# A change to a kernel

A Trainium2 kernel in raw Bass. Each change is traced through the code before it is run; then its result is given, and at the end why.

## The inputs

From the reference program:

~~~python
kernel_name = 'mk_adaln_d1_jaxref_r4_345ef3'
~~~

The reference program's inputs, by name, type and shape:

~~~text
L0_attn_x: float32 [16, 512, 256]
L0_attn_w_qkv: float32 [256, 768]
L0_attn_w_proj: float32 [256, 256]
L0_attn_b_proj: float32 [256]
L0_ffn_router_weight: float32 [16, 256]
L0_ffn_router_bias: float32 [16]
L0_ffn_w_gate: float32 [16, 128, 256]
L0_ffn_w_up: float32 [16, 128, 256]
L0_ffn_w_down: float32 [16, 256, 128]
L0_c: float32 [16, 256]
L0_wmod: float32 [256, 1536]
~~~

## The kernel

This version passes the check below. Parts that the changes do not touch are left out, as marked.

~~~python
from contextlib import ExitStack
import numpy as np
import concourse.bass as bass
from concourse import mybir
ALU = mybir.AluOpType
ACT = mybir.ActivationFunctionType
F32 = mybir.dt.float32
F32R = mybir.dt.float32r
BF16 = mybir.dt.bfloat16
AX_X = mybir.AxisListType.X
P = 128
BATCH, SEQ, DIM = 16, 512, 256
HEADS, HD = 16, 16
EXPERTS, INNER = 16, 128
GROUPS, TOP_GROUPS, TOP_K = 4, 2, 4
ROUTED_SCALE = 2.5
EPS = 1e-5
TILES = SEQ // P
KC = DIM // P
PAIRS = HEADS // 2
STRIP = 64
MROW = 48
OG = 4
SCALE = HD ** -0.5
NEG = -1e9
S_FILLS = 7
T_FILLS = 3
KT_AT = {0: 0, 1: SEQ, 3: SEQ + 3 * P, 2: 2 * SEQ}
PROBS = 2 * SEQ + 2 * P
ROUTER_STEPS = 36
EXPERT_W = 2 * KC * INNER + DIM
PRODUCTS = ((0, 0), (0, 1), (1, 0))
HALF = SEQ // 2
UNITS = 2 * EXPERTS
IN_TAIL = 12
class Signal:
    def __init__(self, sem, per):
        self.sem, self.per = sem, per
    def at(self, b, k):
        return b * self.per + k
def wait(eng, signal, b, k):
    value = signal.at(b, k)
    if isinstance(value, int) and value <= 0:
        return
    eng.wait_ge(signal.sem, value)
def wait_apart(eng, signal, b, k, passed):
    wait(eng, signal, b, k)
    eng.sem_inc(passed.sem, 1)
def build(nc, x, wqkv, wproj, bproj, rw, rbias, wex, ct, wmod, cosq, sinq, tril_bias, ident, pick, out):
    with ExitStack() as ctx:
        def sb(name, shape, dt=F32):
            return ctx.enter_context(nc.sbuf_tensor(name, shape, dt))
        def ps(name, shape):
            return ctx.enter_context(nc.psum_tensor(name, shape, F32))
        def signal(name, per):
            return Signal(ctx.enter_context(nc.semaphore(name)), per)
# ... lines 57 to 59 left out
        w_part = [sb(n, [P, EXPERTS, EXPERT_W], F32R) for n in ("w_high", "w_low")]
# ... lines 61 to 65 left out
        pick_r = sb("pick_r", [2 * EXPERTS, EXPERTS], F32R)
# ... lines 67 to 75 left out
        QT = sb("QT", [P, PAIRS, SEQ], F32R)
        KT = sb("KT", [P, PAIRS, SEQ], F32R)
        V = sb("V", [P, TILES, HEADS, HD + 1])
        probs = sb("probs", [P, 2, PROBS])
        OT = sb("OT", [P, HEADS // OG, SEQ])
# ... lines 81 to 86 left out
        mt = sb("mt", [P, TILES, P])
        cT = sb("cT", [2 * EXPERTS, SEQ], F32R)
        modA = sb("modA", [P, 4])
        modB = sb("modB", [P, 4])
# ... lines 91 to 95 left out
        before = sb("before", [P, TILES * GROUPS * GROUPS])
# ... lines 97 to 100 left out
        QS, KS = stacks[:, 0], stacks[:, 1]
# ... lines 102 to 105 left out
        R = work[:, :, :].rearrange("p s n -> p (s n)").rearrange("p (i n) -> p i n", i=16)
        w_mod = [flat[:, 0:6 * DIM], OT[:, :, :].rearrange("p g n -> p (g n)")[:, 0:6 * DIM]]
        c_sb, c_e, c_d, c_r, c_s = (flat[:, 6 * DIM + i * 32:6 * DIM + i * 32 + 32] for i in range(5))
        gfin = flat[0:BATCH, 6 * DIM + 160:9 * DIM + 160].rearrange("p (t n) -> p t n", t=3)
        g16, sg16 = work[0:BATCH, 0, :], work[0:BATCH, 1, :]
        b16 = o_tok[0:BATCH, 0, :]
        stage = [t[:, :, :].rearrange("p t d -> p (t d)")[:, 0:EXPERT_W] for t in (x1, x1_prev)]
        ps_s = ps("ps_s", [P, 2, SEQ])
        ps_t = ps("ps_t", [P, 2, SEQ])
        ps_o = ps("ps_o", [P, SEQ])
        ps_g = ps("ps_g", [P, SEQ])
        ps_y = ps("ps_y", [P, SEQ])
        ps_c = ps("ps_c", [P, SEQ])
        gate_dram = nc.dram_tensor("gate_dram", (BATCH, 3, DIM), F32).ap()
        weights_in = signal("weights_in", 0)
        consts_in = signal("consts_in", 0)
        mod_in = signal("mod_in", 0)
        expert_in = [signal(f"expert_in{i}", 0) for i in range(2)]
        w_high_done = signal("w_high_done", 0)
        w_low_done = signal("w_low_done", 0)
        setup_v = signal("setup_v", 0)
        o_cleared = signal("o_cleared", 0)
# ... lines 128 to 132 left out
        xres_loaded = signal("xres_loaded", 16)
        prev_copied = signal("prev_copied", 16)
        gates_loaded = signal("gates_loaded", 32)
        gateb_loaded = signal("gateb_loaded", 16)
        stored = signal("stored", 32)
        consts_set = signal("consts_set", 3)
        s_filled = signal("s_filled", PAIRS * S_FILLS)
        t_filled = signal("t_filled", HEADS * T_FILLS)
        pv_done = signal("pv_done", HEADS)
        g_done, u_done, c_done = (signal(n, UNITS) for n in ("g_done", "u_done", "c_done"))
        d_done = signal("d_done", UNITS)
        h1_tr = signal("h1_tr", KC)
        o_tr = signal("o_tr", TILES)
        qkv_done = signal("qkv_done", TILES)
        on_tr = signal("on_tr", 2)
        proj_done = signal("proj_done", 2)
        h2_tr = signal("h2_tr", KC)
        logits_done = signal("logits_done", 1)
        c_tr = signal("c_tr", 1)
        stack_tr = signal("stack_tr", 4 * TILES)
        exp_done = signal("exp_done", HEADS * T_FILLS)
        ot_ready = signal("ot_ready", HEADS // OG)
        tanh_done = signal("tanh_done", UNITS)
        a_high_done = signal("a_high_done", UNITS)
        a_low_done = signal("a_low_done", UNITS)
        h2_high = signal("h2_high", KC)
        h2_low = signal("h2_low", KC)
        h1_ready = signal("h1_ready", KC)
        rounded = signal("rounded", 2 * TILES)
        v_ready = signal("v_ready", TILES)
        on_ready = signal("on_ready", 2)
        stack_ready = signal("stack_ready", 4 * TILES)
        h2_ready = signal("h2_ready", KC)
        rexp_done = signal("rexp_done", 1)
        ct_ready = signal("ct_ready", 1)
        s_used = signal("s_used", PAIRS * S_FILLS)
        m_high = signal("m_high", PAIRS)
        m_ready = signal("m_ready", PAIRS)
        gt_done, gu_done, a_ready = (signal(n, UNITS) for n in ("gt_done", "gu_done", "a_ready"))
        ln1 = signal("ln1", 4)
        ln2 = signal("ln2", 4)
        mod_a = signal("mod_a", 1)
        mod_b = signal("mod_b", 1)
        linv = signal("linv", TILES)
        o_tok_ready = signal("o_tok_ready", TILES)
        roped = signal("roped", TILES)
        low_ready = signal("low_ready", TILES)
        ga_mul = signal("ga_mul", 2)
# ... lines 181 to 191 left out
        LAST = BATCH - 1
        def every_batch(eng, first, middle, last):
            first(0)
            with eng.Fori(1, LAST) as b:
                middle(b)
            last(LAST)
        block = ctx.enter_context(nc.Block())
        def after_pair(p):
            first = (5 * p + 1) // 2
            return list(range(first, (5 * p + 6) // 2))
        assert [u for p in range(PAIRS) for u in after_pair(p)] == list(range(UNITS - IN_TAIL))
        @block.sync
        def _(sp):
            def dram_x(b):
                return x[b].rearrange("(t p) d -> p t d", p=P)
            def gate_rows(b, lo, hi):
                src = gate_dram[b, lo:hi, :]
                return bass.AP(src.tensor, src.offset, [[0, P], [DIM, hi - lo], [1, DIM]]) if isinstance(b, int) \
                    else gate_dram[bass.ds(b, 1), lo:hi, :].broadcast_to([P, hi - lo, DIM])
            sp.dma_start(x_in[:], dram_x(0)).then_inc(x_loaded.sem, 16)
            sp.dma_start(c_sb, ct).then_inc(mod_in.sem, 16)
            for c in range(KC):
                sp.dma_start(w_mod[c], wmod[:, c, :]).then_inc(mod_in.sem, 16)
            sp.dma_start(b16, bproj.broadcast_to([BATCH, DIM])).then_inc(mod_in.sem, 16)
            sp.dma_start(idn[:], ident).then_inc(consts_in.sem, 16)
            sp.dma_start(cos_t[:], cosq).then_inc(consts_in.sem, 16)
            sp.dma_start(sin_t[:], sinq).then_inc(consts_in.sem, 16)
            sp.dma_start(mask[:], tril_bias).then_inc(consts_in.sem, 16)
            sp.dma_start(pick_f[:], pick).then_inc(consts_in.sem, 16)
            sp.dma_start(rb[:], rbias.broadcast_to([P, EXPERTS])).then_inc(consts_in.sem, 16)
            sp.dma_start(w_qkv[:], wqkv).then_inc(weights_in.sem, 16)
            sp.dma_start(w_proj[:], wproj).then_inc(weights_in.sem, 16)
# ... lines 224 to 233 left out
            def set_aside(b):
                wait(sp, x1_ready, b, 2)
                wait(sp, ln2, b, 4)
                wait(sp, stored, b - 1, 32)
                sp.dma_start(x1_prev[:], x1[:]).then_inc(prev_copied.sem, 16)
                wait(sp, y_ready, b - 1, 2)
                sp.dma_start(gate_b[:], gate_rows(b, 1, 2).rearrange("p o d -> p (o d)")).then_inc(gateb_loaded.sem, 16)
            def store(b):
                dst = out[b].rearrange("(t p) d -> p t d", p=P)
                for f in range(2):
                    wait(sp, out_ready, b, f + 1)
                    sp.dma_start(dst[:, 2 * f:2 * f + 2, :], x1_prev[:, 2 * f:2 * f + 2, :]).then_inc(stored.sem, 16)
# ... lines 246 to 262 left out
            store(LAST)
            sp.wait_ge(stored.sem, 32 * BATCH)
        @block.tensor
        def _(pe):
            mm = nc.tensor.matmul
            def fill_s(b, p, k):
                f = p * S_FILLS + k
                wait(pe, s_used, b, f - 1)
                bank = ps_s[:, f % 2, :]
                if k == S_FILLS - 1:
                    wait(pe, m_ready, b, p + 1)
                    for t in range(TILES):
                        ins = nc.tensor.transpose(bank[:, t * P:(t + 1) * P], mt[:, t, :], idn[:])
                else:
                    r0 = STRIP * (k // 3)
                    for qt, at, n in (((3, 0, SEQ),), ((2, 0, 3 * P),), ((0, 0, 2 * P), (1, 2 * P, 2 * P)))[k % 3]:
                        ins = mm(bank[:, at:at + n], QT[r0:r0 + MROW, p, qt * P:(qt + 1) * P],
                                 KT[r0:r0 + MROW, p, 0:n], start=True, stop=True)
                ins.then_inc(s_filled.sem, 1)
            def fill_t(b, h, k):
                f = h * T_FILLS + k
                if k == 0 and h % 2 == 0:
                    wait(pe, s_used, b, (h // 2 + 1) * S_FILLS)
                wait(pe, exp_done, b, f - 1)
                if f < 2:
                    wait(pe, ct_ready, b - 1, 1)
                bank = ps_t[:, f % 2, :]
                r0, p = STRIP * (h % 2), h // 2
                for kt, at, q0 in (((0, 0, 0),), ((3, 2 * P, 2 * P), (1, 0, P)), ((2, 0, 2 * P),))[k]:
                    ins = mm(bank[:, at:at + SEQ - q0], KT[r0:r0 + STRIP, p, kt * P:(kt + 1) * P],
                             QT[r0:r0 + STRIP, p, q0:SEQ], start=True, stop=True)
                ins.then_inc(t_filled.sem, 1)
            def values(b, h):
# ... lines 296 to 302 left out
                for kt in range(TILES):
                    n = SEQ - kt * P
                    ins = mm(ps_o[r0:r0 + HD + 1, kt * P:SEQ], V[:, kt, h, :], probs[:, h % 2, KT_AT[kt]:KT_AT[kt] + n],
                             start=kt == 0, stop=kt == TILES - 1)
                ins.then_inc(pv_done.sem, 1)
            def gate_or_up(b, u, which):
                e, t0 = u % EXPERTS, HALF * (u // EXPERTS)
                n = 0
                for c in range(KC):
                    w0 = (KC * which + c) * INNER
                    for a, x_ in PRODUCTS:
                        n += 1
                        ins = mm(ps_g[:, which * HALF:(which + 1) * HALF], w_part[a][:, e, w0:w0 + INNER],
                                 h2_part[x_][:, c, t0:t0 + HALF], start=n == 1, stop=n == KC * len(PRODUCTS))
                ins.then_inc((g_done, u_done)[which].sem, 1)
            def gate(b, u):
                if u == 0:
                    wait(pe, h2_low, b, KC)
                wait(pe, gu_done, b, u)
                gate_or_up(b, u, 0)
            def up(b, u):
                wait(pe, tanh_done, b, u + 1)
                wait(pe, gt_done, b, u + 1)
                gate_or_up(b, u, 1)
            def weight(b, u):
                if u == 0:
                    wait(pe, ct_ready, b, 1)
                wait(pe, a_ready, b, u)
                t0 = HALF * (u // EXPERTS)
                mm(ps_c[:, 0:HALF], pick_r[:, u % EXPERTS:u % EXPERTS + 1].broadcast_to([2 * EXPERTS, P]),
                   cT[:, t0:t0 + HALF], start=True, stop=True).then_inc(c_done.sem, 1)
            def down(b, u):
                e = u % EXPERTS
                wait(pe, a_low_done, b, u + 1)
                if e == 0:
                    if u:
                        wait(pe, y_ready, b, 1)
                    else:
                        wait(pe, y_ready, b - 1, 2)
                for t in range(2):
                    for n, (a, w) in enumerate(PRODUCTS):
                        ins = mm(ps_y[:, t * DIM:(t + 1) * DIM], a_part[a][:, u % 2, t * P:(t + 1) * P],
                                 w_part[w][:, e, 2 * KC * INNER:EXPERT_W], start=e == 0 and t == 0 and n == 0,
                                 stop=e == EXPERTS - 1 and n == len(PRODUCTS) - 1, skip_group_check=True)
                ins.then_inc(d_done.sem, 1)
            def unit(b, u):
                gate(b, u)
                up(b, u)
                weight(b, u)
                if u:
                    down(b, u - 1)
            def attention(b, moe):
                m = b - 1
                wait(pe, stack_ready, b, 4 * TILES)
                for k in range(S_FILLS):
                    fill_s(b, 0, k)
                for p in range(PAIRS):
                    h0, h1, more = 2 * p, 2 * p + 1, p + 1 < PAIRS
                    u = after_pair(p)
                    if more:
                        fill_s(b, p + 1, 0)
                    fill_t(b, h0, 0)
                    if moe:
                        gate(m, u[0])
                    if more:
                        fill_s(b, p + 1, 1)
                    fill_t(b, h0, 1)
                    if moe:
                        up(m, u[0])
                    if more:
                        fill_s(b, p + 1, 2)
                    fill_t(b, h0, 2)
                    if more:
                        fill_s(b, p + 1, 3)
                    if moe:
                        weight(m, u[0])
                        if u[0]:
                            down(m, u[0] - 1)
                    if more:
                        fill_s(b, p + 1, 4)
                    if p:
                        values(b, h0 - 1)
                    if more:
                        fill_s(b, p + 1, 5)
                    fill_t(b, h1, 0)
                    if moe:
                        gate(m, u[1])
                    fill_t(b, h1, 1)
                    if moe:
                        up(m, u[1])
                    fill_t(b, h1, 2)
                    if moe:
                        weight(m, u[1])
                        down(m, u[1] - 1)
                    if more:
                        fill_s(b, p + 1, 6)
                    values(b, h0)
                    if moe:
                        for v in u[2:]:
                            unit(m, v)
                values(b, HEADS - 1)
            def h1_transposes(b):
                wait(pe, ln1, b, 4)
                for c in range(KC):
                    bank = ps_s[:, c, :]
                    for t in range(TILES):
                        ins = nc.tensor.transpose(bank[:, t * P:(t + 1) * P], x_in[:, t, c * P:(c + 1) * P], idn[:])
                    ins.then_inc(h1_tr.sem, 1)
            def qkv(b, t):
                if t == 0:
                    wait(pe, h1_ready, b, KC)
                wait(pe, roped, b, t)
                wait(pe, v_ready, b, t)
                hT = [h1T[:, c, t * P:(t + 1) * P] for c in range(KC)]
                for c in range(KC):
                    mm(ps_s[:, 0, :], hT[c], w_qkv[:, c, 0:2 * DIM], start=c == 0, stop=c == KC - 1)
                at = (t % 2) * DIM
                for c in range(KC):
                    ins = mm(ps_s[:, 1, at:at + DIM], hT[c], w_qkv[:, c, 2 * DIM:3 * DIM], start=c == 0, stop=c == KC - 1)
                ins.then_inc(qkv_done.sem, 1)
            def stack(b, t):
# ... lines 424 to 437 left out
            def o_transposes(b, t):
                if t == 0:
                    wait(pe, ot_ready, b, HEADS // OG)
                if t:
                    wait(pe, o_tok_ready, b, t)
                for g in range(HEADS // OG):
                    ins = nc.tensor.transpose(ps_o[:, g * P:(g + 1) * P], OT[:, g, t * P:(t + 1) * P], idn[:])
                ins.then_inc(o_tr.sem, 1)
            def on_transposes(b, f):
                wait(pe, o_tok_ready, b, TILES)
                if f:
                    wait(pe, x1_ready, b, 1)
                for t in (2 * f, 2 * f + 1):
                    for c in range(KC):
                        at = (t % 2) * DIM + c * P
                        ins = nc.tensor.transpose(ps_o[:, at:at + P], o_tok[:, t, c * P:(c + 1) * P], idn[:])
                    if t % 2:
                        ins.then_inc(on_tr.sem, 1)
            def project(b, f):
                wait(pe, on_ready, b, f + 1)
                for t in (2 * f, 2 * f + 1):
                    for c in range(KC):
                        ins = mm(ps_o[:, (t % 2) * DIM:(t % 2 + 1) * DIM], onT[:, c, t * P:(t + 1) * P],
                                 w_proj[:, c, :], start=c == 0, stop=c == KC - 1)
                ins.then_inc(proj_done.sem, 1)
            def h2_transposes(b, c):
                if c == 0:
                    wait(pe, ln2, b, 4)
                wait(pe, h2_ready, b, c)
                for t in range(TILES):
                    ins = nc.tensor.transpose(ps_o[:, t * P:(t + 1) * P], x_in[:, t, c * P:(c + 1) * P], idn[:])
                ins.then_inc(h2_tr.sem, 1)
            def logits(b):
                wait(pe, h2_ready, b, KC)
                for t in range(TILES):
                    for c in range(KC):
                        ins = mm(ps_o[:, t * EXPERTS:(t + 1) * EXPERTS], h2T[:, c, t * P:(t + 1) * P],
                                 w_router[:, c, :], start=c == 0, stop=c == KC - 1)
                ins.then_inc(logits_done.sem, 1)
            def weight_transposes(b):
                wait(pe, router, b, ROUTER_STEPS)
                for t in range(TILES):
                    ins = nc.tensor.transpose(ps_o[0:2 * EXPERTS, t * P:(t + 1) * P], cs[:, t, :], idn[:])
                ins.then_inc(c_tr.sem, 1)
            def tail(b, moe, more):
                n, m = b + 1, b - 1
                def units(*us):
                    if moe:
                        for u in us:
                            unit(m, UNITS - IN_TAIL + u)
# ... lines 488 to 522 left out
                if moe:
                    down(m, UNITS - 1)
                h2_transposes(b, 0)
                if more:
                    stack(n, 3)
                h2_transposes(b, 1)
                logits(b)
                weight_transposes(b)
            pe.wait_ge(mod_in.sem, 64)
            pe.wait_ge(setup_v.sem, 3)
            scT = c_s.rearrange("p (c b) -> p c b", c=KC)
            for i, (a, col) in enumerate([(1, 0), (1, 1), (0, 0), (0, 1), (4, 0), (4, 1), (3, 0), (3, 1)]):
                for c in range(KC):
                    ins = mm(ps_c[:, i * BATCH:(i + 1) * BATCH], w_mod[c][:, a * DIM + col * P:a * DIM + (col + 1) * P],
                             scT[:, c, :], start=c == 0, stop=c == KC - 1)
            ins.then_inc(setup_t.sem, 1)
            pe.wait_ge(o_cleared.sem, 1)
            for i, a in enumerate((2, 5)):
                for c in range(KC):
                    ins = mm(ps_o[0:BATCH, i * DIM:(i + 1) * DIM], scT[:, c, :], w_mod[c][:, a * DIM:(a + 1) * DIM],
                             start=c == 0, stop=c == KC - 1)
            ins.then_inc(setup_t.sem, 1)
            pe.wait_ge(consts_in.sem, 96)
# ... lines 546 to 551 left out
            def batch(b, moe, more):
                attention(b, moe)
                tail(b, moe, more)
            every_batch(pe, lambda b: batch(b, False, True), lambda b: batch(b, True, True),
                        lambda b: batch(b, True, False))
            for u in range(UNITS):
                unit(LAST, u)
            down(LAST, UNITS - 1)
        @block.scalar
        def _(ac):
            def copy(dst, src):
                return nc.scalar.activation(dst, src, ACT.Copy)
            def exps(b, h, k):
                f = h * T_FILLS + k
                wait(ac, t_filled, b, f + 1)
                if k == 0:
                    wait(ac, pv_done, b, h - 1)
                at, n = ((0, SEQ), (SEQ, SEQ), (2 * SEQ, 2 * P))[k]
                nc.scalar.activation(probs[:, h % 2, at:at + n], ps_t[:, f % 2, 0:n], ACT.Exp, scale=SCALE)\
                    .then_inc(exp_done.sem, 1)
            def high(b, u):
                wait(ac, a_ready, b, u + 1)
                if u >= 2:
                    wait(ac, d_done, b, u - 1)
                else:
                    wait(ac, d_done, b - 1, UNITS)
                copy(a_part[0][:, u % 2, :], act[:, u % 2, :]).then_inc(a_high_done.sem, 1)
            def tanh(b, u):
                wait(ac, g_done, b, u + 1)
                if u >= 2:
                    wait(ac, a_low_done, b, u - 1)
                else:
                    wait(ac, a_low_done, b - 1, UNITS)
                nc.scalar.activation(act[:, u % 2, :], ps_g[:, 0:HALF], ACT.Tanh, scale=0.5).then_inc(tanh_done.sem, 1)
            def unit(b, u):
                if u:
                    high(b, u - 1)
                tanh(b, u)
            def o_out(b, g):
                wait(ac, pv_done, b, OG * (g + 1))
                wait(ac, stack_tr, b, 4 * TILES)
                copy(OT[:, g, :], ps_o[:]).then_inc(ot_ready.sem, 1)
            def attention(b, moe):
                m = b - 1
                for p in range(PAIRS):
                    u = after_pair(p)
                    exps(b, 2 * p, 0)
                    if moe:
                        unit(m, u[0])
                    exps(b, 2 * p, 1)
                    exps(b, 2 * p, 2)
                    if p and (2 * p - 1) % OG == OG - 1:
                        o_out(b, (2 * p - 1) // OG)
                    exps(b, 2 * p + 1, 0)
                    if moe:
                        unit(m, u[1])
                    exps(b, 2 * p + 1, 1)
                    exps(b, 2 * p + 1, 2)
                    if moe:
                        for v in u[2:]:
                            unit(m, v)
                o_out(b, HEADS // OG - 1)
            def h1_out(b):
                wait(ac, mod_a, b, 1)
                wait(ac, pv_done, b - 1, HEADS)
                for c in range(KC):
                    wait(ac, h1_tr, b, c + 1)
                    nc.scalar.activation(h1T[:, c, :], ps_s[:, c, :], ACT.Identity,
                                         scale=modA[:, c:c + 1], bias=modA[:, 2 + c:3 + c]).then_inc(h1_ready.sem, 1)
            def v_out(b, t):
                wait(ac, qkv_done, b, t + 1)
                wait(ac, pv_done, b - 1, HEADS)
                copy(V[:, t, :, 0:HD], ps_s[:, 1, (t % 2) * DIM:(t % 2 + 1) * DIM].rearrange("p (h d) -> p h d", d=HD))\
                    .then_inc(v_ready.sem, 1)
            def round_qk(b, t):
                wait(ac, rope_sum, b, t + 1)
                wait(ac, stack_tr, b, 4 * t)
                if t == 0:
                    wait(ac, o_tr, b - 1, TILES)
                src = work[:, 0, :].rearrange("p (s h d) -> p s h d", s=2, d=HD)
                for i, (dst, step) in enumerate(((QS, 2), (KS, 1))):
                    view = dst[:, :, 0:MROW].rearrange("p h (s d) -> p s h d", d=HD)[:, 0:step + 1:step]
                    nc.scalar.activation(view.bitcast(F32R), src[:, i:i + 1].broadcast_to([P, 2, HEADS, HD]), ACT.Copy)\
                        .then_inc(rounded.sem, 1)
            def stack_out(b, t):
                for k in range(4):
                    f = 4 * t + k
                    wait(ac, stack_tr, b, f + 1)
                    if t == 0 and k == 0:
                        wait(ac, t_filled, b - 1, HEADS * T_FILLS)
                    dst = (QT, KT)[k // 2][:, 4 * (k % 2):4 * (k % 2) + 4, t * P:(t + 1) * P]
                    copy(dst, ps_t[:, f % 2, :].rearrange("p (j n) -> p j n", j=4)).then_inc(stack_ready.sem, 1)
            def on_out(b, f):
                wait(ac, on_tr, b, f + 1)
                src = ps_o[:].rearrange("p (t c n) -> p c t n", t=2, c=KC)
                dst = onT[:, :, 2 * f * P:(2 * f + 2) * P].rearrange("p c (t n) -> p c t n", t=2)
                copy(dst, src).then_inc(on_ready.sem, 1)
            def h2_out(b, c):
                if c == 0:
                    wait(ac, mod_b, b, 1)
                    if not (isinstance(b, int) and b == LAST):
                        wait(ac, qkv_done, b + 1, TILES)
                    wait(ac, u_done, b - 1, UNITS)
                wait(ac, h2_tr, b, c + 1)
                nc.scalar.activation(h2T[:, c, :], ps_o[:], ACT.Identity,
                                     scale=modB[:, c:c + 1], bias=modB[:, 2 + c:3 + c]).then_inc(h2_ready.sem, 1)
                wait(ac, h2_ready, b, c + 1)
                copy(h2_part[0][:, c, :], h2T[:, c, :]).then_inc(h2_high.sem, 1)
            def tail(b, moe, more):
                n, m = b + 1, b - 1
                def units(*us):
                    if moe:
                        for u in us:
                            unit(m, UNITS - IN_TAIL + u)
# ... lines 666 to 696 left out
                if moe:
                    high(m, UNITS - 1)
                h2_out(b, 0)
                if more:
                    stack_out(n, 3)
                h2_out(b, 1)
                wait(ac, logits_done, b, 1)
                nc.scalar.activation(R[:, 0, :], ps_o[:, 0:TILES * EXPERTS], ACT.Exp, scale=-1.0)\
                    .then_inc(rexp_done.sem, 1)
                wait(ac, c_tr, b, 1)
                wait(ac, c_done, b - 1, UNITS)
                copy(cT[:], ps_o[0:2 * EXPERTS, :]).then_inc(ct_ready.sem, 1)
            ac.wait_ge(mod_in.sem, 64)
            nc.scalar.activation(c_e, c_sb, ACT.Exp, scale=-1.0).then_inc(setup_a.sem, 1)
            ac.wait_ge(setup_p.sem, 5)
            ac.wait_ge(gates_out.sem, 16)
            h1_out(0)
            for t in range(TILES):
                v_out(0, t)
                round_qk(0, t)
                stack_out(0, t)
            for e in range(EXPERTS):
                ac.wait_ge(expert_in[e % 2].sem, 16 * (e // 2 + 1))
                copy(w_part[0][:, e, :], stage[e % 2]).then_inc(w_high_done.sem, 1)
            def batch(b, moe, more):
                attention(b, moe)
                tail(b, moe, more)
            every_batch(ac, lambda b: batch(b, False, True), lambda b: batch(b, True, True),
                        lambda b: batch(b, True, False))
            for u in range(UNITS):
                unit(LAST, u)
            high(LAST, UNITS - 1)
        @block.vector
        def _(ve):
            tt, ts, stt = nc.vector.tensor_tensor, nc.vector.tensor_scalar, nc.vector.scalar_tensor_tensor
            def row_max(b, p, k):
                f = p * S_FILLS + k
                wait_apart(ve, s_filled, b, f + 1, ve_passed)
                h = 2 * p + k // 3
                for qt, at in (((3, 0),), ((2, 0),), ((0, 0), (1, 2 * P)))[k % 3]:
                    n = (qt + 1) * P
                    ins = nc.vector.tensor_tensor_reduce(
                        out=ps_s[:, f % 2, at:at + n], in0=ps_s[:, f % 2, at:at + n], in1=mask[:, SEQ - n:SEQ], scale=1.0,
                        scalar=-3.0e38, op0=ALU.add, op1=ALU.max, accum_out=mmax[:, h, qt:qt + 1])
                ins.then_inc(s_used.sem, 1)
            def maxima(b, p):
                wait(ve, s_used, b, p * S_FILLS + 6)
                wait(ve, s_filled, b, p * S_FILLS)
                src = mmax[:, 2 * p:2 * p + 2, :]
                dst = mt[:, :, :].rearrange("p t (h r) -> p h t r", h=2)
                high, low = dst[:, :, :, MROW:MROW + 1], dst[:, :, :, MROW + 1:MROW + 2]
                src = src.unsqueeze(3)
                ts(high.bitcast(F32R), src, -1.0, None, ALU.mult).then_inc(m_high.sem, 1)
                wait(ve, m_high, b, p + 1)
                stt(out=low.bitcast(F32R).rearrange("p h t o -> p h (t o)"), in0=src.rearrange("p h t o -> p h (t o)"),
                    scalar=-1.0, in1=high.rearrange("p h t o -> p h (t o)"), op0=ALU.mult, op1=ALU.subtract)\
                    .then_inc(m_ready.sem, 1)
            def maxima_in(b, p):
                f = p * S_FILLS + S_FILLS - 1
                wait(ve, s_filled, b, f + 1)
                tt(QT[:, p, :], ps_s[:, f % 2, :], QT[:, p, :].bitcast(F32), ALU.add).then_inc(s_used.sem, 1)
            def gate_tanh(b, u):
                wait(ve, tanh_done, b, u + 1)
                buf = act[:, u % 2, :]
                stt(out=buf, in0=buf, scalar=1.0, in1=ps_g[:, 0:HALF], op0=ALU.add, op1=ALU.mult)\
                    .then_inc(gt_done.sem, 1)
            def gate_up(b, u):
                wait(ve, u_done, b, u + 1)
                wait(ve, gt_done, b, u + 1)
                buf = act[:, u % 2, :]
                tt(buf, buf, ps_g[:, HALF:SEQ], ALU.mult).then_inc(gu_done.sem, 1)
            def weigh(b, u):
                wait(ve, c_done, b, u + 1)
                wait(ve, gu_done, b, u + 1)
                buf = act[:, u % 2, :]
                tt(buf, buf, ps_c[:, 0:HALF], ALU.mult).then_inc(a_ready.sem, 1)
                if u % EXPERTS == 0 and u:
                    scaled(b, 0)
            def unit(b, u):
                gate_tanh(b, u)
                gate_up(b, u)
                weigh(b, u)
            def scaled(b, f):
                wait(ve, d_done, b, EXPERTS * (f + 1))
                if f == 0:
                    wait(ve, gateb_loaded, b, 16)
                    wait(ve, out_ready, b - 1, 2)
                else:
                    wait(ve, out_ready, b, 1)
                tt(y_sb[:, :].rearrange("p (t d) -> p t d", t=2), ps_y[:].rearrange("p (t d) -> p t d", t=2),
                   gate_b[:, :].unsqueeze(1).broadcast_to([P, 2, DIM]), ALU.mult).then_inc(y_ready.sem, 1)
            def norm(b, src, dst, sig, rs, first):
                if first:
                    for t in range(TILES):
                        ins = nc.vector.bn_stats(stats[:, t, :], src[:, t, :])
                    ins.then_inc(sig.sem, 1)
                    wait_apart(ve, sig, b, 1, ve_passed)
# ... lines 794 to 798 left out
                else:
                    wait(ve, rs, b, 1)
                    for t in range(TILES):
                        ins = ts(dst[:, t, :], src[:, t, :], mv[:, t, 0:1], rstd[:, t:t + 1], ALU.subtract, ALU.mult)
                    ins.then_inc(sig.sem, 1)
            def norm1(b, first):
                if first:
                    wait(ve, x_loaded, b, 16)
                    wait(ve, rstd2, b - 2, 1)
                norm(b, x_in, x_in, ln1, rstd1, first)
            def attention(b, moe, more):
                m = b - 1
                def reds(*ks):
                    if p + 1 < PAIRS:
                        for k in ks:
                            row_max(b, p + 1, k)
                for k in range(S_FILLS - 1):
                    row_max(b, 0, k)
                maxima(b, 0)
                maxima_in(b, 0)
                for p in range(PAIRS):
                    u = after_pair(p)
                    reds(0, 1)
                    if moe:
                        gate_tanh(m, u[0])
                    reds(2, 3)
                    if moe:
                        gate_up(m, u[0])
                    reds(4)
                    if moe:
                        weigh(m, u[0])
                    reds(5)
                    if p + 1 < PAIRS:
                        maxima(b, p + 1)
                    if moe:
                        gate_tanh(m, u[1])
                        gate_up(m, u[1])
                        weigh(m, u[1])
                    if p + 1 < PAIRS:
                        maxima_in(b, p + 1)
                    if moe:
                        for v in u[2:]:
                            unit(m, v)
                    if more and p == 2:
                        norm1(b + 1, True)
                    if more and p == 4:
                        norm1(b + 1, False)
                    if more and p == 5:
                        wait(ve, h1_ready, b, KC)
                        nc.vector.tensor_copy(modA[:], mods_of(b + 1, 0)).then_inc(mod_a.sem, 1)
                    if p == 5:
                        wait(ve, h2_ready, b - 1, KC)
                        nc.vector.tensor_copy(modB[:], mods_of(b, 4)).then_inc(mod_b.sem, 1)
            def mods_of(b, lo):
                if isinstance(b, int):
                    return mods[:, b, lo:lo + 4]
                return mods[:, bass.ds(b, 1), lo:lo + 4].rearrange("p o n -> p (o n)")
            def o_token(b, t):
                wait(ve, o_tr, b, t + 1)
                wait(ve, on_tr, b - 1, 2)
                src = ps_o[:].rearrange("p (h r) -> p h r", r=32)
                nc.vector.reciprocal(lin[:, t % 2, :].unsqueeze(2), src[:, :, HD:HD + 1]).then_inc(linv.sem, 1)
                wait(ve, linv, b, t + 1)
                tt(o_tok[:, t, :].rearrange("p (h d) -> p h d", d=HD), src[:, :, 0:HD],
                   lin[:, t % 2, :].unsqueeze(2).broadcast_to([P, HEADS, HD]), ALU.mult).then_inc(o_tok_ready.sem, 1)
            def rope(b, t):
                wait(ve, qkv_done, b, t + 1)
                wait(ve, low_ready, b, t)
                wait(ve, rounded, b, 2 * t)
                wait(ve, rope_sum, b, t)
                src = ps_s[:, 0, :].rearrange("p (h s d) -> p h s d", s=2, d=HD // 2)
                c = work[:, 1, :].rearrange("p (h s d) -> p h s d", s=2, d=HD // 2)
                full = [P, 2 * HEADS, 2, HD // 2]
                tt(work[:, 0, :].rearrange("p (g d) -> p g d", d=HD // 2),
                   ps_s[:, 0, :].rearrange("p (g d) -> p g d", d=HD // 2),
                   cos_t[:, t:t + 1, :].broadcast_to([P, 4 * HEADS, HD // 2]), ALU.mult)
                tt(c, src[:, :, ::-1, :], sin_t[:, t:t + 1, :, :].broadcast_to(full), ALU.mult).then_inc(roped.sem, 1)
            def low_qk(b, t):
                wait(ve, rounded, b, 2 * t + 2)
                src = work[:, 0, :].rearrange("p (s h d) -> p s h d", s=2, d=HD)
                tt(QS[:, :, HD:2 * HD].bitcast(F32R), src[:, 0], QS[:, :, 0:HD], ALU.subtract)
                tt(KS[:, :, 2 * HD:3 * HD].bitcast(F32R), src[:, 1], KS[:, :, 0:HD], ALU.subtract)\
                    .then_inc(low_ready.sem, 1)
            def residual(b, f):
# ... lines 883 to 886 left out
                t1 = y_sb[:, :].rearrange("p (t d) -> p t d", t=2)
                tt(view, view, gates[:, 1:2, :].broadcast_to([P, 2, DIM]), ALU.add).then_inc(xg_add.sem, 1)
                wait(ve, proj_done, b, f + 1)
                wait(ve, x1_ready, b, f)
                wait(ve, out_ready, b - 1, 1)
                tt(t1, ps_o[:].rearrange("p (t d) -> p t d", t=2), gates[:, 0:1, :].broadcast_to([P, 2, DIM]),
                   ALU.mult).then_inc(ga_mul.sem, 1)
                wait(ve, ga_mul, b, f + 1)
                wait(ve, xg_add, b, f + 1)
                tt(view, view, t1, ALU.add).then_inc(x1_ready.sem, 1)
            def h2_rest(b, c):
                wait(ve, h2_high, b, c + 1)
                tt(h2_part[1][:, c, :], h2T[:, c, :], h2_part[0][:, c, :].bitcast(F32), ALU.subtract)\
                    .then_inc(h2_low.sem, 1)
            def route(b):
                k = [0]
                def step(ins, then=wait):
                    k[0] += 1
                    ins.then_inc(router.sem, 1)
                    then(ve, router, b, k[0])
                G = GROUPS
# ... lines 908 to 968 left out
            def tail(b, moe, more):
                n, m = b + 1, b - 1
                def units(*us):
                    if moe:
                        for u in us:
                            unit(m, UNITS - IN_TAIL + u)
# ... lines 975 to 994 left out
                wait(ve, x1_ready, b, 2)
                norm(b, x1, x_in, ln2, rstd2, True)
                if more:
                    rope(n, 2)
# ... lines 999 to 1013 left out
                route(b)
            nc.vector.memset(ps_o[:], 0.0).then_inc(o_cleared.sem, 1)
            ve.wait_ge(setup_a.sem, 1)
            ts(c_d, c_e, 1.0, None, ALU.add).then_inc(setup_v.sem, 1)
            ve.wait_ge(setup_v.sem, 1)
            nc.vector.reciprocal(c_r, c_d).then_inc(setup_v.sem, 1)
            ve.wait_ge(setup_v.sem, 2)
            tt(c_s, c_r, c_sb, ALU.mult).then_inc(setup_v.sem, 1)
            ve.wait_ge(setup_t.sem, 1)
            src = ps_c[:, 0:8 * BATCH].rearrange("p (i b) -> p b i", i=8)
            for i, add in enumerate((1.0, 0.0, 1.0, 0.0)):
                ins = ts(mods[:, :, 2 * i:2 * i + 2], src[:, :, 2 * i:2 * i + 2], add, None, ALU.add)
            ins.then_inc(setup_v.sem, 1)
            ve.wait_ge(setup_t.sem, 2)
            ts(g16, ps_o[0:BATCH, :], 0.0, 2.0, ALU.is_ge, ALU.mult).then_inc(setup_v.sem, 1)
            ve.wait_ge(setup_v.sem, 5)
            ts(g16, g16, -1.0, None, ALU.add).then_inc(setup_v.sem, 1)
            ts(sg16, ps_o[0:BATCH, :], -1.0, None, ALU.mult).then_inc(setup_v.sem, 1)
            ve.wait_ge(setup_v.sem, 7)
            stt(out=sg16, in0=sg16, scalar=0.25, in1=ps_o[0:BATCH, :], op0=ALU.max, op1=ALU.max).then_inc(setup_v.sem, 1)
            ve.wait_ge(setup_v.sem, 8)
            tt(gfin[:, 0:2, :].rearrange("p t n -> p (t n)"), g16, sg16, ALU.mult).then_inc(setup_v.sem, 1)
            ve.wait_ge(setup_v.sem, 9)
            tt(gfin[:, 2, :], gfin[:, 0, :], b16, ALU.mult).then_inc(setup_v.sem, 1)
            ve.wait_ge(consts_in.sem, 96)
            ve.wait_ge(setup_v.sem, 10)
            nc.vector.tensor_copy(pick_r[:], pick_f[:]).then_inc(setup_v.sem, 1)
            nc.vector.memset(pfx[:], 0.0).then_inc(setup_v.sem, 1)
            ve.wait_ge(setup_v.sem, 12)
            ve.wait_ge(setup_p.sem, 5)
            norm1(0, True)
            norm1(0, False)
            nc.vector.tensor_copy(modA[:], mods[:, 0, 0:4]).then_inc(mod_a.sem, 1)
# ... lines 1047 to 1049 left out
            for e in range(EXPERTS):
                ve.wait_ge(w_high_done.sem, e + 1)
                tt(w_part[1][:, e, :], stage[e % 2], w_part[0][:, e, :].bitcast(F32), ALU.subtract)\
                    .then_inc(w_low_done.sem, 1)
            def batch(b, moe, more):
                attention(b, moe, more)
                tail(b, moe, more)
            every_batch(ve, lambda b: batch(b, False, True), lambda b: batch(b, True, True),
                        lambda b: batch(b, True, False))
            for u in range(UNITS):
# ... lines 1060 to 1063 left out
            def mask_probs(b, h):
                wait_apart(po, exp_done, b, T_FILLS * (h + 1), po_passed)
                buf = probs[:, h % 2, :]
                a = bass.AP(buf.tensor, buf.offset, [buf.ap[0], [SEQ, 3], [1, P]])
                po.affine_select(out=a, in_=a, compare_op=ALU.is_ge, fill=0.0, base=0,
                                 pattern=[[0, 3], [1, P]], channel_multiplier=-1).then_inc(masked.sem, 1)
                d = probs[:, h % 2, KT_AT[3]:KT_AT[3] + P]
                po.affine_select(out=d, in_=d, compare_op=ALU.is_ge, fill=0.0, base=0,
                                 pattern=[[1, P]], channel_multiplier=-1).then_inc(masked.sem, 1)
            def rope_add(b, t):
                wait(po, roped, b, t + 1)
                po.tensor_tensor(work[:, 0, :], work[:, 0, :], work[:, 1, :], ALU.add).then_inc(rope_sum.sem, 1)
            def inv_std(b, sig, rs):
                wait(po, sig, b, 3)
                po.tensor_tensor(rstd[:], vare[:], half[:], ALU.pow).then_inc(rs.sem, 1)
            def low(b, u):
                wait(po, a_high_done, b, u + 1)
                po.tensor_tensor(a_part[1][:, u % 2, :], act[:, u % 2, :], a_part[0][:, u % 2, :].bitcast(F32),
                                 ALU.subtract).then_inc(a_low_done.sem, 1)
                if u == EXPERTS:
                    add_stream(b, 0)
            def add_stream(b, f):
                if f == 0:
                    wait(po, prev_copied, b, 16)
                wait(po, y_ready, b, f + 1)
                x_ = x1_prev[:, 2 * f:2 * f + 2, :].rearrange("p t d -> p (t d)")
                po.tensor_tensor(x_, x_, y_sb[:], ALU.add).then_inc(out_ready.sem, 1)
            def stack_constants(b):
                wait_apart(po, o_tr, b - 1, TILES, po_passed)
                po.memset(QS[:, :, MROW:STRIP], 0.0).then_inc(consts_set.sem, 1)
                po.memset(KS[:, :, MROW:MROW + 2], 1.0).then_inc(consts_set.sem, 1)
                po.memset(KS[:, :, MROW + 2:STRIP], 0.0).then_inc(consts_set.sem, 1)
            def attention(b, moe, more):
                m = b - 1
                for p in range(PAIRS):
                    u = after_pair(p)
                    if moe and u[0]:
                        low(m, u[0] - 1)
                    mask_probs(b, 2 * p)
                    if moe:
                        low(m, u[1] - 1)
                    mask_probs(b, 2 * p + 1)
                    if moe:
                        for v in u[2:]:
                            low(m, v - 1)
                    if more and p == 3:
                        inv_std(b + 1, ln1, rstd1)
            def tail(b, moe, more):
                n, m = b + 1, b - 1
                def units(*us):
                    if moe:
                        for u in us:
                            low(m, UNITS - IN_TAIL + u - 1)
# ... lines 1117 to 1149 left out
            def batch(b, moe, more):
                attention(b, moe, more)
                tail(b, moe, more)
# ... lines 1153 to 1157 left out
def kernel(L0_attn_x, L0_attn_w_qkv, L0_attn_w_proj, L0_attn_b_proj, L0_ffn_router_weight, L0_ffn_router_bias,
# ... lines 1159 to 1161 left out
    def rows(w):
        w = np.asarray(w)
        return w.reshape(KC, P, w.shape[1]).transpose(1, 0, 2)
# ... lines 1165 to 1192 left out
    args = {n: nc.dram_tensor(n, a.shape, mybir.dt.from_np(a.dtype), kind="ExternalInput").ap() for n, a in arrays.items()}
    y = nc.dram_tensor("y", (BATCH, SEQ, DIM), F32, kind="ExternalOutput").ap()
# ... lines 1195 to 1198 left out
~~~

## The check

Each version is built for the chip and then run in the instruction-level simulator with its race detector on. The run must end, and the outputs must be finite and agree with the reference within bounds. A version can fail by a data race, a semaphore race, a deadlock, NaN or inf, wrong values, a read of memory that it has not written, or a refusal by the build. The simulator fills memory that was never written with NaN and refuses most reads of bytes that still belong to an earlier tile.

## Change 1, to the kernel above

~~~diff
--- before.py
+++ after.py
@@ -115,7 +115,7 @@
         ps_o = ps("ps_o", [P, SEQ])
         ps_g = ps("ps_g", [P, SEQ])
         ps_y = ps("ps_y", [P, SEQ])
-        ps_c = ps("ps_c", [P, SEQ])
+        ps_u = ps("ps_u", [P, SEQ])
         gate_dram = nc.dram_tensor("gate_dram", (BATCH, 3, DIM), F32).ap()
         weights_in = signal("weights_in", 0)
         consts_in = signal("consts_in", 0)
@@ -139,7 +139,7 @@
         s_filled = signal("s_filled", PAIRS * S_FILLS)
         t_filled = signal("t_filled", HEADS * T_FILLS)
         pv_done = signal("pv_done", HEADS)
-        g_done, u_done, c_done = (signal(n, UNITS) for n in ("g_done", "u_done", "c_done"))
+        g_done, u_done = (signal(n, UNITS) for n in ("g_done", "u_done"))
         d_done = signal("d_done", UNITS)
         h1_tr = signal("h1_tr", KC)
         o_tr = signal("o_tr", TILES)
@@ -168,7 +168,7 @@
         s_used = signal("s_used", PAIRS * S_FILLS)
         m_high = signal("m_high", PAIRS)
         m_ready = signal("m_ready", PAIRS)
-        gt_done, gu_done, a_ready = (signal(n, UNITS) for n in ("gt_done", "gu_done", "a_ready"))
+        gt_done, gw_done, a_ready = (signal(n, UNITS) for n in ("gt_done", "gw_done", "a_ready"))
         ln1 = signal("ln1", 4)
         ln2 = signal("ln2", 4)
         mod_a = signal("mod_a", 1)
@@ -312,25 +312,24 @@
                     w0 = (KC * which + c) * INNER
                     for a, x_ in PRODUCTS:
                         n += 1
-                        ins = mm(ps_g[:, which * HALF:(which + 1) * HALF], w_part[a][:, e, w0:w0 + INNER],
+                        ins = mm((ps_g, ps_u)[which][:, 0:HALF], w_part[a][:, e, w0:w0 + INNER],
                                  h2_part[x_][:, c, t0:t0 + HALF], start=n == 1, stop=n == KC * len(PRODUCTS))
                 ins.then_inc((g_done, u_done)[which].sem, 1)
             def gate(b, u):
                 if u == 0:
                     wait(pe, h2_low, b, KC)
-                wait(pe, gu_done, b, u)
+                wait(pe, gw_done, b, u)
+                weight(b, u)
                 gate_or_up(b, u, 0)
             def up(b, u):
-                wait(pe, tanh_done, b, u + 1)
-                wait(pe, gt_done, b, u + 1)
+                wait(pe, a_ready, b, u)
                 gate_or_up(b, u, 1)
             def weight(b, u):
                 if u == 0:
                     wait(pe, ct_ready, b, 1)
-                wait(pe, a_ready, b, u)
                 t0 = HALF * (u // EXPERTS)
-                mm(ps_c[:, 0:HALF], pick_r[:, u % EXPERTS:u % EXPERTS + 1].broadcast_to([2 * EXPERTS, P]),
-                   cT[:, t0:t0 + HALF], start=True, stop=True).then_inc(c_done.sem, 1)
+                mm(ps_g[:, HALF:SEQ], pick_r[:, u % EXPERTS:u % EXPERTS + 1].broadcast_to([2 * EXPERTS, P]),
+                   cT[:, t0:t0 + HALF], start=True, stop=True)
             def down(b, u):
                 e = u % EXPERTS
                 wait(pe, a_low_done, b, u + 1)
@@ -348,7 +347,6 @@
             def unit(b, u):
                 gate(b, u)
                 up(b, u)
-                weight(b, u)
                 if u:
                     down(b, u - 1)
             def attention(b, moe):
@@ -375,7 +373,6 @@
                     if more:
                         fill_s(b, p + 1, 3)
                     if moe:
-                        weight(m, u[0])
                         if u[0]:
                             down(m, u[0] - 1)
                     if more:
@@ -392,7 +389,6 @@
                         up(m, u[1])
                     fill_t(b, h1, 2)
                     if moe:
-                        weight(m, u[1])
                         down(m, u[1] - 1)
                     if more:
                         fill_s(b, p + 1, 6)
@@ -533,7 +529,7 @@
             scT = c_s.rearrange("p (c b) -> p c b", c=KC)
             for i, (a, col) in enumerate([(1, 0), (1, 1), (0, 0), (0, 1), (4, 0), (4, 1), (3, 0), (3, 1)]):
                 for c in range(KC):
-                    ins = mm(ps_c[:, i * BATCH:(i + 1) * BATCH], w_mod[c][:, a * DIM + col * P:a * DIM + (col + 1) * P],
+                    ins = mm(ps_u[:, i * BATCH:(i + 1) * BATCH], w_mod[c][:, a * DIM + col * P:a * DIM + (col + 1) * P],
                              scT[:, c, :], start=c == 0, stop=c == KC - 1)
             ins.then_inc(setup_t.sem, 1)
             pe.wait_ge(o_cleared.sem, 1)
@@ -704,7 +700,7 @@
                 nc.scalar.activation(R[:, 0, :], ps_o[:, 0:TILES * EXPERTS], ACT.Exp, scale=-1.0)\
                     .then_inc(rexp_done.sem, 1)
                 wait(ac, c_tr, b, 1)
-                wait(ac, c_done, b - 1, UNITS)
+                wait(ac, g_done, b - 1, UNITS)
                 copy(cT[:], ps_o[0:2 * EXPERTS, :]).then_inc(ct_ready.sem, 1)
             ac.wait_ge(mod_in.sem, 64)
             nc.scalar.activation(c_e, c_sb, ACT.Exp, scale=-1.0).then_inc(setup_a.sem, 1)
@@ -760,22 +756,21 @@
                 buf = act[:, u % 2, :]
                 stt(out=buf, in0=buf, scalar=1.0, in1=ps_g[:, 0:HALF], op0=ALU.add, op1=ALU.mult)\
                     .then_inc(gt_done.sem, 1)
+            def weigh(b, u):
+                wait(ve, gt_done, b, u + 1)
+                buf = act[:, u % 2, :]
+                tt(buf, buf, ps_g[:, HALF:SEQ], ALU.mult).then_inc(gw_done.sem, 1)
             def gate_up(b, u):
                 wait(ve, u_done, b, u + 1)
-                wait(ve, gt_done, b, u + 1)
+                wait(ve, gw_done, b, u + 1)
                 buf = act[:, u % 2, :]
-                tt(buf, buf, ps_g[:, HALF:SEQ], ALU.mult).then_inc(gu_done.sem, 1)
-            def weigh(b, u):
-                wait(ve, c_done, b, u + 1)
-                wait(ve, gu_done, b, u + 1)
-                buf = act[:, u % 2, :]
-                tt(buf, buf, ps_c[:, 0:HALF], ALU.mult).then_inc(a_ready.sem, 1)
+                tt(buf, buf, ps_u[:, 0:HALF], ALU.mult).then_inc(a_ready.sem, 1)
                 if u % EXPERTS == 0 and u:
                     scaled(b, 0)
             def unit(b, u):
                 gate_tanh(b, u)
+                weigh(b, u)
                 gate_up(b, u)
-                weigh(b, u)
             def scaled(b, f):
                 wait(ve, d_done, b, EXPERTS * (f + 1))
                 if f == 0:
@@ -823,17 +818,17 @@
                         gate_tanh(m, u[0])
                     reds(2, 3)
                     if moe:
+                        weigh(m, u[0])
+                    reds(4)
+                    if moe:
                         gate_up(m, u[0])
-                    reds(4)
-                    if moe:
-                        weigh(m, u[0])
                     reds(5)
                     if p + 1 < PAIRS:
                         maxima(b, p + 1)
                     if moe:
                         gate_tanh(m, u[1])
+                        weigh(m, u[1])
                         gate_up(m, u[1])
-                        weigh(m, u[1])
                     if p + 1 < PAIRS:
                         maxima_in(b, p + 1)
                     if moe:
@@ -1020,7 +1015,7 @@
             ve.wait_ge(setup_v.sem, 2)
             tt(c_s, c_r, c_sb, ALU.mult).then_inc(setup_v.sem, 1)
             ve.wait_ge(setup_t.sem, 1)
-            src = ps_c[:, 0:8 * BATCH].rearrange("p (i b) -> p b i", i=8)
+            src = ps_u[:, 0:8 * BATCH].rearrange("p (i b) -> p b i", i=8)
             for i, add in enumerate((1.0, 0.0, 1.0, 0.0)):
                 ins = ts(mods[:, :, 2 * i:2 * i + 2], src[:, :, 2 * i:2 * i + 2], add, None, ALU.add)
             ins.then_inc(setup_v.sem, 1)
~~~

### Trace

1. Hunks in order.
 - PSUM tensor `ps_c` becomes `ps_u`, same `[P, SEQ]` shape.
 - Signal `c_done` is removed, and `gu_done` becomes `gw_done`.
 - `gate_or_up` writes `ps_g[:, 0:HALF]` for gate and `ps_u[:, 0:HALF]` for up.
 - `gate` waits `gw_done` at u, then calls `weight`. `up` waits only `a_ready` at u. `weight` writes `ps_g[:, HALF:SEQ]` with no wait except `ct_ready` at u = 0, and no increment.
 - The separate `weight` calls go from `unit` and from the attention code.
 - Setup matmuls and the `mods` read move to `ps_u`.
 - The scalar copy into `cT` waits `g_done` instead of `c_done`.
 - On Vector the order becomes `gate_tanh`, `weigh`, `gate_up`. `weigh` reads `ps_g[:, HALF:SEQ]`; `gate_up` reads `ps_u`, increments `a_ready`, and holds the `scaled(b, 0)` call. The attention sequence is swapped the same way.

2. PSUM space. `ps_s` 2 banks, `ps_t` 2, then `ps_o`, `ps_g`, `ps_y`, `ps_u` one each: 8 banks of 2 KiB, the same total. The weight output is 256 fp32 at byte 1024 of its bank, within one bank.

3. Do two groups in `ps_g` destroy each other? `gate` issues `weight` (one matmul, start and stop both True) and then six gate matmuls, the first with start. The Trainium skill's PSUM page says a first matmul clears written bits over the whole bank but not data. The weight product is complete and gets no further accumulation, so its data stay. Nothing is issued between the six gate matmuls into this bank, so their bits stay set from n = 1 to n = 6. The `up` group is alone in `ps_u`. No partial sum is lost.

4. The weight matmul has no increment. Who orders Vector's read of it? For u = 0: PE weight, gate 1 to 6, `g_done` = 1; scalar `tanh` waits `g_done` ≥ 1 and gives `tanh_done` = 1; `gate_tanh` waits that and gives `gt_done` = 1; `weigh` waits `gt_done` ≥ 1. The TensorE page states that matmuls start and complete in program order, so the increment on the sixth gate matmul covers the earlier weight matmul. The chain reaches `weigh`.

5. Can unit u + 1 overwrite `ps_g` too early? `gate(b, 1)` waits `gw_done` ≥ 32b + 1, which is `weigh(b, 0)` complete. That follows `gate_tanh(b, 0)`, which follows `tanh(b, 0)`; all three readers of the bank are finished. The wait stands before `weight(b, u)`, so both new writes are behind it. For u = 17, the value is 32b + 17, after `weigh(16)`. At u = 0 of the next batch the value is 32b, which is `weigh(b - 1, 31)`. Both the byte hazard and the bank conflict are ordered.

6. `up` lost `tanh_done` and `gt_done`. Was either protecting anything else? They kept PE off the `ps_g` bank while Scalar and Vector read it. `up` now writes only `ps_u`, whose reader is `gate_up`. `up(b, 1)` waits `a_ready` ≥ 32b + 1, on the very multiply that read `ps_u` in unit 0. For u = 31 the value is 32b + 31. PE on `ps_u` beside Scalar on `ps_g` is two banks. `up` reads `h2_part`; `gate(b, 0)` waited `h2_low`, and the next `h2_out` still waits `u_done(b - 1, UNITS)`.

7. First use of `ps_u` after setup: `up(0, 0)` has value 0, hence no effective wait. Could it hit Vector's read for `mods`? PE passed `gate(0, 0)`, which waits `h2_low` ≥ 2. `h2_rest` waits `h2_high`, after `h2_out`, which waits `mod_b`; Vector's `mod_b` copy reads `mods`, downstream of the `ps_u` reads on that queue and of the `setup_v` waits at 5 and beyond. The setup increment, the fourth of `setup_v`, is inside the wait for 5. Ordered.

8. The `act` buffer. `gate_tanh` writes it and gives `gt_done`; `weigh` waits `gt_done` u + 1, gives `gw_done`; `gate_up` waits `gw_done` u + 1, gives `a_ready`; `high` waits `a_ready` u + 1. Every same-engine read-after-write has its own wait. The buffer's reuse by `tanh(u)` waits `a_low_done` at u - 1, unchanged. The product is gate × weight × up in another association, a rounding-level difference only.

9. `cT` and `pick_r`. `weight(b, 0)` still waits `ct_ready` at (b, 1), now before gate. Overwriting `cT` for batch b waits `g_done` 32(b - 1) + 32 = 32b: gate 31 of batch b - 1 completed, with its weight matmul before it. For b = 0 the value is 0 and is skipped, with no reader yet. `pick_r` is written in setup before `h2_low` can rise.

10. Could the moved waits deadlock? Attention p = 0: units 0, 1, 2. PE: gate 0, fill 1, up 0, fills 2 and 3, then from p = 1 down. Vector: maxima 0 and 1, `gate_tanh(0)`, maxima 2 and 3, `weigh(0)` needing only its own `gt_done`, maximum 4, then `gate_up(0)` needing `u_done` = 1, issued before fill 2. `gate(1)` needs `weigh(0)`, and `up(1)` needs `gate_up(0)`, which precedes maximum 5; PE has already issued fill 5. Closed. The early `ct_ready` wait at `gate(m, 0)` comes after `fill_t(b, 0, 0)`, which waits the same value.

11. Middle: u = 16 is the second unit at p = 6 (units 15, 16, 17). `gate_up(16)` posts `a_ready`, then `scaled` waits `d_done` 16, from `down(15)`. PE issues up 16, fill_t, then `down(15)`, which needs `low(15)`, fed by `high(15)` in Scalar's `unit(16)`. None waits for `scaled`. `down(16)` waits `y_ready` afterwards. At p = 7 units 18 and 19 follow the same pattern, and the final loop ends at 31 with `down(31)`.

12. In the tail, parts of the code are left out, so the exact interleaving there is not shown. With whole `unit` calls, `up(u)` needs `gate_up(u - 1)`, already earlier than the `gate_tanh(u)` it used to need; `gate` needs less as well. Each of these new PE waits is met no later than the old one.

13. Semaphores. `gw_done` is incremented only by Vector's `weigh`, once per unit, 32 per batch, as `per` states. `a_ready` still has one increment per unit. Nothing clears any of them. `ps_g` and `ps_u` operands are fp32 and each Vector op has one PSUM tensor beside `act` in SBUF, which is legal.

14. Weighing: no fault found. The riskiest access is Vector's read of `ps_g[:, HALF:SEQ]`, written by a matmul without an increment; it closes through `g_done` on the later gate matmul and `wait(ve, gt_done, b, u + 1)`, with reuse closed by `wait(pe, gw_done, b, u)`. The forecast is a pass, the unprinted tail lines being the remaining doubt.

Verdict before the run: it passes the check (chance of passing: 92 in 100).

### Result

The version passed the check.

## Why change 1 passed

A near version failed with a data race:

~~~text
PsumBankConflict: PSUM bank conflict (core 0): Activation READ(ps_g) and the earlier PE WRITE(ps_g) both use PSUM bank 5, partitions 0-31, and nothing orders them: the earlier instruction is PE instruction #493 and engine Activation is only synchronized with PE instructions through #492.
Prior Instruction I-1009 :  PE Matmult wait:S[ct_ready]>=R[PE_PE_every_batch_fori_930_i_snap_933] out=[dt.float32@ps_g_set+256:[[512, 128], [1, 256]]] in=[dt.float32r@cT_set:[[512, 32], [1, 256]], dt.float32r@pick_r_set:[[16, 32], [0, 128]]] start_tensor_calc=True stop_tensor_calc=True tile_size=(32, 128) tile_position=(0, 0)  update:S[c_done]++1
[cut]
~~~

From that version to this one:

~~~diff
--- before.py
+++ after.py
@@ -140,5 +140,5 @@
         t_filled = signal("t_filled", HEADS * T_FILLS)
         pv_done = signal("pv_done", HEADS)
-        g_done, u_done, c_done = (signal(n, UNITS) for n in ("g_done", "u_done", "c_done"))
+        g_done, u_done = (signal(n, UNITS) for n in ("g_done", "u_done"))
         d_done = signal("d_done", UNITS)
         h1_tr = signal("h1_tr", KC)
@@ -320,6 +320,6 @@
                     wait(pe, h2_low, b, KC)
                 wait(pe, gw_done, b, u)
+                weight(b, u)
                 gate_or_up(b, u, 0)
-                weight(b, u)
             def up(b, u):
                 wait(pe, a_ready, b, u)
@@ -330,5 +330,5 @@
                 t0 = HALF * (u // EXPERTS)
                 mm(ps_g[:, HALF:SEQ], pick_r[:, u % EXPERTS:u % EXPERTS + 1].broadcast_to([2 * EXPERTS, P]),
-                   cT[:, t0:t0 + HALF], start=True, stop=True).then_inc(c_done.sem, 1)
+                   cT[:, t0:t0 + HALF], start=True, stop=True)
             def down(b, u):
                 e = u % EXPERTS
@@ -701,5 +701,5 @@
                     .then_inc(rexp_done.sem, 1)
                 wait(ac, c_tr, b, 1)
-                wait(ac, c_done, b - 1, UNITS)
+                wait(ac, g_done, b - 1, UNITS)
                 copy(cT[:], ps_o[0:2 * EXPERTS, :]).then_inc(ct_ready.sem, 1)
             ac.wait_ge(mod_in.sem, 64)
@@ -758,5 +758,4 @@
                     .then_inc(gt_done.sem, 1)
             def weigh(b, u):
-                wait(ve, c_done, b, u + 1)
                 wait(ve, gt_done, b, u + 1)
                 buf = act[:, u % 2, :]
~~~

The weight product moved into the bank that Scalar's `tanh` reads: `ps_g[:, HALF:SEQ]` beside `ps_g[:, 0:HALF]`. What keeps it right is the order in `gate`: `weight(b, u)`, then `gate_or_up(b, u, 0)`. The only PE increment `tanh` waits for is `g_done`, on the last gate matmul. The Trainium skill's TensorE page says matmuls complete in program order, so `g_done` also covers the weight matmul before it. Vector inherits this through `tanh_done` and `gt_done`. `wait(pe, gw_done, b, u)` stands before both writes and holds them until the previous unit's readers are finished.

The near version called `weight` after `gate_or_up`. Its message shows this: the PE write is `ps_g_set+256` with `S[c_done]++1`, instruction #493, while Activation is synchronized only through #492, likely the sixth gate matmul carrying `g_done`. The Activation read is likely `tanh`. The columns are disjoint but the bank is the same, and `c_done` guarded Vector's `weigh` and Scalar's later copy into `cT`, not `tanh`. The deciding rule is in the message and in the skill's PSUM page: two engines must be ordered per bank × quadrant, not per address. That page has such collisions raise an error on trn2 and spoil reads; neither version was run on a chip.

The trace in hindsight. The forecast was right. Step 4 decided it, with step 5 for reuse: the weight matmul precedes the six gate matmuls, so `g_done` covers it for `tanh` and, through `gt_done`, for `weigh`. Step 14 ranked Vector's read as riskiest, whereas the near version broke on Scalar's read of the other half; the chain in step 4 closes both. Recounted: 8 banks, `ps_g` at bank 5, 32 units per batch, units 15, 16, 17 at p = 6. Step 12 rested on left-out tail lines; the result settles that doubt, and the deadlock doubts of steps 10 and 11, for the simulator.

To carry over. When an output moves into a PSUM bank that another engine already reads, check that what this reader waits on, directly or through a chain of other engines' waits, covers the new write, as an increment on a matmul issued at or after it does, even if the columns are disjoint.
